# A change to a kernel

A Trainium2 kernel in raw Bass. Each change is traced through the code before it is run; then its result is given, and at the end why.

## The inputs

From the reference program:

~~~python
kernel_name = 'mk_lm_tower_d1_tok_ids256_r4_71a524'
~~~

The reference program's inputs, by name, type and shape:

~~~text
x: int32 [32, 512]
mask_BS_i0_1: int32 [32, 512]
itok_BS_0_299: int32 [32, 512]
L0_tok_skill_w: float32 [21]
L0_tok_skill_b: float32 [21]
L0_tok_att_w: float32 [21]
L0_tok_att_b: float32 [21]
L0_tok_mast_w: float32 [22]
L0_tok_mast_b: float32 [22]
L0_tok_proj_w: float32 [64, 64]
L0_tok_proj_b: float32 [64]
L0_attn_E: float32 [64, 256]
L0_attn_Dx: float32 [256, 64]
L0_attn_Dy: float32 [256, 64]
L0_ffn_gamma: float32 [64]
L0_ffn_beta: float32 [64]
L0_ffn_Wr: float32 [64, 8]
L0_ffn_br: float32 [8]
L0_ffn_W1: float32 [8, 64, 128]
L0_ffn_b1: float32 [8, 128]
L0_ffn_W2: float32 [8, 128, 64]
L0_ffn_b2: float32 [8, 64]
~~~

## The kernel

This version passes the check below. Parts that the changes do not touch are left out, as marked.

~~~python
from contextlib import ExitStack
import numpy as np
import concourse.bass as bass
from concourse import mybir
F32 = mybir.dt.float32
F16 = mybir.dt.float16
BF16 = mybir.dt.bfloat16
I32 = mybir.dt.int32
U32 = mybir.dt.uint32
ALU = mybir.AluOpType
ACT = mybir.ActivationFunctionType
AX_X = mybir.AxisListType.X
P = 128
B, S = 32, 512
C = S // P
J = B * C
D = 64
NS = 256
NK = NS // P
E = 8
HID = 128
# ... lines 22 to 24 left out
NF = 4
# ... lines 26 to 28 left out
EPS = 1e-5
L1_EPS = 1e-12
RSQRT_SEED = float(0x5F3759DF)
OFF = [0, 512, 896, 1152]
WIDE = [S - P * sc for sc in range(C)]
CAUSAL = OFF[-1] + WIDE[-1]
# ... lines 35 to 42 stand in the diff
        self.eng, self.sem, self.base, self.n = eng, sem, base, 0
    def done(self, instruction):
        instruction.then_inc(self.sem, 1)
        self.n += 1
    def last(self):
        self.eng.wait_ge(self.sem, self.base + self.n)
def wait(eng, sem, value):
    if not isinstance(value, int) or value > 0:
        eng.wait_ge(sem, value)
def program(nc, x, r, skill_w, skill_b, att_w, att_b, mast_w, mast_b, proj_w, proj_b, Ea, Dx, Dy, gamma, beta,
            Wr, br, W1, b1, W2, b2, ident, masks, decays, out):
    with ExitStack() as ctx:
        def sb(name, shape, dt=F32):
            return ctx.enter_context(nc.sbuf_tensor(name, shape, dt))
        def sem(name):
            return ctx.enter_context(nc.semaphore(name))
        def scratch(name, shape, dt):
            return nc.dram_tensor(name, shape, dt, kind="Internal").ap()
        bank = [ctx.enter_context(nc.psum_tensor(f"bank{n}", [P, 512], F32)) for n in range(8)]
        skill_row_d = scratch("skill_row_d", (J, P), BF16)
        upd_d = scratch("upd_d", (J, 2, P), F32)
        factor_d = scratch("factor_d", (B, 2, S), F32)
        table_d = scratch("table_d", (NF, PIECES, D + NS), BF16)
        xi, ri = sb("xi", [J, P], I32), sb("ri", [J, P], I32)
        xf, rf = sb("xf", [J, P]), sb("rf", [J, P])
        ident_f, mask_sb = sb("ident_f", [P, P]), sb("mask_sb", [P, 2 * P])
        causal_f = mask_sb[:, P:2 * P]
        ident_h, ident_b = sb("ident_h", [P, P], F16), sb("ident_b", [P, P], BF16)
        upto_b = sb("upto_b", [P, P], BF16)
        dec = sb("dec", [P, 2 * C + E])
# ... lines 73 to 79 left out
        table = sb("table", [NF, D + NS])
        table_c, table_cT = sb("table_c", [NF, D]), sb("table_cT", [D, NF])
        table_m = sb("table_m", [NF, 1])
        table_p = sb("table_p", [NF, PIECES, D + NS], BF16)
# ... lines 84 to 92 stand in the diff
        w1_sb, w1g = sb("w1_sb", [D, E, HID]), sb("w1g", [D, E, HID])
        w1T = sb("w1T", [HID, E, D])
        w1_scale, w1_inv = sb("w1_scale", [HID, E]), sb("w1_inv", [HID, E])
        w1_p = sb("w1_p", [HID, 2, E, 2, D], F16)
        w1k = sb("w1k", [P, 2, E, HID], F16)
# ... lines 98 to 103 left out
        sel = sb("sel", [P, NP, P], F16)
# ... lines 105 to 110 left out
        rstd, u_scale = sb("rstd", [P, J]), sb("u_scale", [P, J])
# ... lines 112 to 118 left out
        same = sb("same", [P, 2, C * (S + P)], BF16)
        def over(array, at, *shape):
            n = int(np.prod(shape))
            flat = array.bitcast(F32)[:, at:at + n]
            return flat.rearrange("p (a b) -> p a b", a=shape[0]) if len(shape) == 2 else flat
        row_u, row_w, row_nz, row_any, row_one, row_d, row_rstd, row_zero = (
            over(skill_rows[0:B, :], n * S, S) for n in range(8))
        parts_flat = feat_parts[:].rearrange("p j n -> p (j n)")
        same_flat = same[:].rearrange("p side n -> p (side n)")
        relu_b = over(parts_flat, 0, NK, S)
# ... lines 129 to 141 stand in the diff
        xc, xc_t = sb("xc", [P, C, D]), sb("xc_t", [P, C, D])
        x_p, xT = sb("x_p", [P, C, 2 * D], F16), sb("xT", [P, S], F16)
        lg, top, top_i = sb("lg", [P, C, E]), sb("top", [P, C, E]), sb("top_i", [P, C, E], U32)
        gap, tanh_g, wgt = sb("gap", [P, C]), sb("tanh_g", [P, C]), sb("wgt", [P, 2, C])
        pick = sb("pick", [P, 2, C, E])
        w_p, wT = sb("w_p", [P, C, P], F16), sb("wT", [P, S], F16)
        wb = over(skill_rows[:], E * S, NP, S)
        hid = over(skill_rows[:], 0, E, S)
        tm = over(skill_rows[:], (E + NP) * S, NP, S)
        half, acc = over(parts_flat, 6 * S, 2, S), over(parts_flat, 8 * S, S)
# ... lines 152 to 165 left out
        parts_in, pe_parts, weights_in = sem("parts_in"), sem("pe_parts"), sem("weights_in")
# ... lines 167 to 169 left out
        feats_in, pe_featT, featT_in = sem("feats_in"), sem("pe_featT"), sem("featT_in")
        pe_h0, pe_g2 = sem("pe_h0"), sem("pe_g2")
        h0_in, sum_a, sum_v, h0_stats = sem("h0_in"), sem("sum_a"), sem("sum_v"), sem("h0_stats")
# ... lines 173 to 193 stand in the diff
        n_bank, h_bank = [mA, mB], [hA, hB]
        tp_h = tp[:, :].bitcast(F16)
# ... lines 196 to 203 stand in the diff
            return ap.unsqueeze(2).to_broadcast([ap.shape[0], ap.shape[1], n])
        def h_of(b):
            return h_all[:, bass.ds(b * C * D, C * D)].rearrange("p (c d) -> p c d", c=C)
        block = ctx.enter_context(nc.Block())
        @block.sync
        def _(sp):
            sp.dma_start(xi[:], x.rearrange("b (c p) -> (b c) p", p=P)).then_inc(ld_x, 16)
            sp.dma_start(ri[:], r.rearrange("b (c p) -> (b c) p", p=P)).then_inc(ld_x, 16)
            sp.dma_start(ident_f[:], ident).then_inc(ld_c, 16)
            sp.dma_start(mask_sb[:], masks).then_inc(ld_c, 16)
            sp.dma_start(dec[:], decays).then_inc(ld_c, 16)
            sp.dma_start(proj_sb[:], proj_w).then_inc(ld_w, 16)
            sp.dma_start(projb[:], proj_b.unsqueeze(0)).then_inc(ld_w, 16)
            sp.wait_ge(zeroed, 1)
            sp.dma_start(s4[0:D3, 0:1], skill_w.unsqueeze(1)).then_inc(ld_w, 16)
            sp.dma_start(s4[D3:2 * D3, 1:2], att_w.unsqueeze(1)).then_inc(ld_w, 16)
            sp.dma_start(s4[2 * D3:D, 2:3], mast_w.unsqueeze(1)).then_inc(ld_w, 16)
            sp.dma_start(s4[0:D3, 3:4], skill_b.unsqueeze(1)).then_inc(ld_w, 16)
            sp.dma_start(s4[D3:2 * D3, 3:4], att_b.unsqueeze(1)).then_inc(ld_w, 16)
            sp.dma_start(s4[2 * D3:D, 3:4], mast_b.unsqueeze(1)).then_inc(ld_w, 16)
# ... lines 224 to 229 left out
            for q in range(4):
                sp.dma_start(skill_rows[:, q * n:(q + 1) * n],
                             rows[:, q * n:(q + 1) * n].to_broadcast([P, n])).then_inc(ld_rows[q], 16)
# ... lines 233 to 250 left out
            def load_factor(b):
                wait(sp, dv_x, 2 * b)
# ... lines 253 to 255 left out
            def store(b):
                sp.wait_ge(dv_out, b + 1)
                sp.dma_start(out[bass.ds(b, 1)].rearrange("o (c p) d -> p (o c) d", p=P), o_sb[:]).then_inc(st_out, 16)
# ... lines 259 to 267 left out
        def _(pool):
            pool.memset(s4[:], 0.0).then_inc(zeroed, 1)
            pool.dma_start(gam2[0:D, :], gamma.unsqueeze(1)).then_inc(ld_w3, 16)
            pool.dma_start(gam2[D:P, :], gamma.unsqueeze(1)).then_inc(ld_w3, 16)
            pool.dma_start(bet[:], beta.unsqueeze(1)).then_inc(ld_w3, 16)
            pool.dma_start(wr_sb[0:D, :], Wr).then_inc(ld_w3, 16)
            pool.dma_start(wr_sb[D:P, :], Wr).then_inc(ld_w3, 16)
            pool.dma_start(br_sb[:], br.unsqueeze(0).to_broadcast([P, E])).then_inc(ld_w3, 16)
# ... lines 276 to 281 left out
            low = sel[0:2 * E, :, :].rearrange("k q (two m) -> k q two m", two=2)
# ... lines 283 to 292 left out
            def centred_input(b):
# ... lines 294 to 296 left out
                wait(pool, po_ub, b)
                pool.tensor_tensor(ub_t[:], h_of(b), wide(mean_h0[:, bass.ds(b * C, C)], D), ALU.subtract)\
                    .then_inc(po_in, 1)
# ... lines 300 to 309 stand in the diff
            def centred(b):
                pool.wait_ge(dv_h, b + 1)
                wait(pool, po_xc, b)
                pool.tensor_tensor(h_scale[:], t_h[:, 2, :], power[:], ALU.pow).then_inc(po_h_scale, 1)
                pool.tensor_tensor(xc_t[:], h_of(b), wide(h_mean[:], D), ALU.subtract).then_inc(po_xt, 1)
                wait(pool, po_xl, b)
                pool.wait_ge(po_h_scale, b + 1)
                pool.wait_ge(po_xt, b + 1)
                pool.tensor_tensor(xc[:], xc_t[:], wide(h_scale[:], D), ALU.mult).then_inc(po_xc, 1)
            def centred_low(b):
                pool.wait_ge(ac_xh, b + 1)
                pool.tensor_tensor(x_p[:, :, D:2 * D], xc[:], x_p[:, :, 0:D], ALU.subtract).then_inc(po_xl, 1)
            def add_pairs(b, n):
                pool.wait_ge(dv_tm, NP * b + 2 * n + 2)
                wait(pool, po_acc, b)
                pool.tensor_tensor(half[:, n, :], tm[:, 2 * n, :], tm[:, 2 * n + 1, :], ALU.add).then_inc(po_half, 1)
            def add_halves(b):
                pool.wait_ge(po_half, 2 * b + 2)
                wait(pool, pe_fold, b)
                pool.tensor_tensor(acc[:], half[:, 0, :], half[:, 1, :], ALU.add).then_inc(po_acc, 1)
            def turn(i, att, res, mlp, done, ahead):
                if done:
                    add_pairs(i - 3, 1)
                if res:
                    z_scale(i - 1)
                if done:
                    add_halves(i - 3)
                if res:
# ... lines 338 to 345 stand in the diff
                    weighted_input(i + 1)
                if mlp:
                    add_pairs(i - 2, 0)
# ... lines 349 to 353 left out
            with pool.Fori(0, B // 2 - 2) as two:
                turn(2 * two + 3, True, True, True, True, True)
                turn(2 * two + 4, True, True, True, True, True)
# ... lines 357 to 362 left out
        def _(act):
            act.dma_start(w1_sb[:], W1.rearrange("e d h -> d e h")).then_inc(ld_w2, 16)
            act.dma_start(b1_sb[:], b1).then_inc(ld_w2, 16)
            act.dma_start(dy_sb[:], Dy.rearrange("(k p) d -> p k d", p=P)).then_inc(ld_w2, 16)
            act.dma_start(e_sb[:], Ea).then_inc(ld_w2, 16)
            act.dma_start(w2_sb[:], W2.rearrange("e h d -> h e d")).then_inc(ld_w2, 16)
            act.dma_start(b2_sb[:], b2.rearrange("(q two) d -> q (two d)", two=2)).then_inc(ld_w2, 16)
            act.wait_ge(ld_c, 48)
            act.activation(tanh_g[:], dec[:, 0:C], ACT.Gelu)
            def group(g, side):
                act.wait_ge(pe_h0, g + 1)
                act.activation(h_all[:, bass.ds(g * GROUP * D, GROUP * D)], h0_bank[side][:, :], ACT.Copy)\
                   .then_inc(h0_in, 1)
                for n in range(GROUP // 2 - 1):
                    act.wait_ge(pe_g2, (GROUP // 2) * g + n + 1)
                    for k in range(2):
                        pre = bank[2 + n][:, k * NS:(k + 1) * NS]
                        act.activation(pre, pre, ACT.Relu,
                                       accum_out=upd_sum[:, bass.ds(g * GROUP + 2 * n + k, 1)]).then_inc(sum_a, 1)
            with act.Fori(0, NG // 2) as pair:
                group(2 * pair, 0)
                group(2 * pair + 1, 1)
            def off_diagonal(b, sc):
                act.wait_ge(dv_diag, C * b + sc + 1)
# ... lines 387 to 400 stand in the diff
                act.activation(x_p[:, :, 0:D], xc[:], ACT.Copy).then_inc(ac_xh, 1)
            def centred_T(b):
                act.wait_ge(pe_xT, b + 1)
                wait(act, pe_hid, E * b)
                wait(act, pe_lg, b)
                act.activation(xT[:], tp_h[:, 0:S], ACT.Copy).then_inc(ac_xT, 1)
# ... lines 407 to 414 left out
            def weights_T(b):
                act.wait_ge(pe_wT2, b + 1)
                wait(act, pe_wb, NP * b)
                act.activation(wT[:], ly_w[:, :], ACT.Copy).then_inc(ac_wT, 1)
            def weights_wide(b, q):
                act.wait_ge(pe_wb, NP * b + q + 1)
                wait(act, dv_tm, NP * b - NP + q + 1)
                act.activation(wb[:, q, :], tp[:, :], ACT.Copy).then_inc(ac_wb, 1)
# ... lines 423 to 429 stand in the diff
                    off_diagonal(i, 0)
                if mlp:
                    tanh(k)
                if att:
                    off_diagonal(i, 1)
                if mlp:
                    gelu(k, 0)
                if mlp:
                    gelu(k, 1)
                if att:
# ... lines 440 to 458 stand in the diff
                    gelu(k, 7)
                    weights_wide(k, 3)
                if res:
                    centred_T(r)
                if att:
                    z_copy(i)
            act.wait_ge(weights_in, 1)
# ... lines 466 to 468 left out
            with act.Fori(0, B // 2 - 2) as two:
                turn(2 * two + 3, True, True, True, True, True)
                turn(2 * two + 4, True, True, True, True, True)
# ... lines 472 to 475 left out
        def _(dve):
            s = Steps(dve, dve_set)
            def op(instruction):
                s.done(instruction)
                s.last()
            def rsqrt(y, v, t, chain):
                chain.done(dve.tensor_scalar(y.bitcast(I32), v.bitcast(I32), -0.5, RSQRT_SEED, ALU.mult, ALU.add))
# ... lines 483 to 506 left out
            dve.tensor_copy(ident_h[:], ident_f[:]).then_inc(ids_ready, 1)
            dve.tensor_copy(ident_b[:], ident_f[:]).then_inc(ids_ready, 1)
# ... lines 509 to 521 left out
            dve.tensor_tensor(right_parts[:, :, 3], feat_t[:], right_parts[:, :, 2], ALU.subtract).then_inc(tok_in, 1)
# ... lines 523 to 527 left out
            op(dve.tensor_reduce(table_m[:], table[:, 0:D], AX_X, ALU.add))
            op(dve.tensor_scalar(table_m[:], table_m[:], 1.0 / D, None, ALU.mult))
            dve.tensor_scalar(table_c[:], table[:, 0:D], table_m[:, 0:1], None, ALU.subtract).then_inc(tab_c_in, 1)
# ... lines 531 to 533 left out
            op(dve.tensor_copy(table[:, D:D + NS], bank[3][0:NF, P:P + NS]))
            op(dve.tensor_copy(table_p[:, 0, :], table[:]))
            op(dve.tensor_tensor(table_r[:], table[:], table_p[:, 0, :], ALU.subtract))
            op(dve.tensor_copy(table_p[:, 1, :], table_r[:]))
            op(dve.tensor_tensor(table_r[:], table_r[:], table_p[:, 1, :], ALU.subtract))
# ... lines 539 to 543 left out
            dve.tensor_scalar(bet_wide[:], bet_wide[:], bet[:, 0:1], None, ALU.add).then_inc(wide_beta, 1)
            op(dve.tensor_scalar(wr_g[:], wr_sb[:], gam2[:, 0:1], None, ALU.mult))
            op(dve.tensor_copy(wr_p[:, 0, :], wr_g[:]))
            op(dve.tensor_tensor(wr_r[:], wr_g[:], wr_p[:, 0, :], ALU.subtract))
            op(dve.tensor_copy(wr_p[:, 1, :], wr_r[:]))
            op(dve.tensor_tensor(wr_p[:, 2, :], wr_r[:], wr_p[:, 1, :], ALU.subtract))
            def power_of_two(scale, inverse):
# ... lines 551 to 563 stand in the diff
            op(dve.tensor_tensor(b1T[:], b1T[:], bank[5][:, 0:E], ALU.add))
            op(dve.tensor_tensor(br_sb[:], br_sb[:], bank[5][:, E:2 * E], ALU.add))
            w1T_ps = bank[6][:, :].rearrange("h (e d) -> h e d", e=E)
            op(dve.tensor_reduce(w1_scale[:], w1T_ps, AX_X, ALU.max, apply_absolute_value=True))
            power_of_two(w1_scale[:], w1_inv[:])
            op(dve.tensor_tensor(w1T[:], w1T_ps, wide(w1_inv[:], D), ALU.mult))
            op(dve.tensor_copy(w1_p[:, 0, :, 0, :], w1T[:]))
            op(dve.tensor_copy(w1_p[:, 0, :, 1, :], w1T[:]))
            op(dve.tensor_tensor(w1_p[:, 1, :, 0, :], w1T[:], w1_p[:, 0, :, 0, :], ALU.subtract))
            dve.tensor_copy(w1_p[:, 1, :, 1, :], w1_p[:, 1, :, 0, :]).then_inc(parts_in, 1)
            op(dve.tensor_copy(eT[:].rearrange("p k d -> p (k d)"), bank[5][:, P:2 * P]))
# ... lines 575 to 585 stand in the diff
                    dve.tensor_scalar(same[:, side, sc * (S + P):(sc + 1) * S],
                                      skill_rows[:, bass.ds(b * S + sc * P, WIDE[sc])],
                                      skill_T[:, bass.ds(b * C + sc, 1)], None, ALU.is_equal).then_inc(same_raw, 1)
                dve.wait_ge(same_raw, C * (b + 1))
                own = same[:, side, :].rearrange("p (c w) -> p c w", c=C)[:, :, 0:P]
                dve.tensor_tensor(own, own, upto_b[:].unsqueeze(1).to_broadcast([P, C, P]), ALU.mult)\
# ... lines 592 to 613 left out
            def cut(source):
                for piece in range(PIECES):
                    at = feat_parts[:, :, NF * piece:NF * (piece + 1)].rearrange("p j f -> p f j")
# ... lines 617 to 630 left out
            def group(g, side):
                dve.wait_ge(h0_in, g + 1)
                wait(dve, h0_stats, g - 1)
                for n in range(GROUP):
                    dve.bn_stats(stat_g[:, side, n, :], h0_bank[side][:, n * D:(n + 1) * D]).then_inc(h0_bn, 1)
                dve.wait_ge(pe_g2, (GROUP // 2) * (g + 1))
                for k in range(2):
                    at = g * GROUP + GROUP - 2 + k
                    pre = bank[5][:, k * NS:(k + 1) * NS]
                    dve.tensor_scalar(pre, pre, 0.0, None, ALU.max, ALU.add,
                                      accum_out=upd_sum[:, bass.ds(at, 1)]).then_inc(sum_v, 1)
                dve.wait_ge(h0_bn, GROUP * (g + 1))
                dve.tensor_copy(stat_h0[:, bass.ds(g * GROUP, GROUP), :], stat_g[:, side]).then_inc(h0_stats, 1)
# ... lines 644 to 669 left out
            dve.tensor_copy(upd_T[:].rearrange("j two p -> j (two p)"), bank[1][:, 0:2 * P]).then_inc(updT_in, 1)
# ... lines 671 to 694 left out
            def scan(b):
                dve.wait_ge(ld_factor, 16 * (b + 1))
                wait(dve, pe_s, C * b)
                wait(dve, dv_y, NK * b)
                for k in range(NK):
                    dve.wait_ge(pe_pre, NK * b + k + 1)
                    dve.scalar_tensor_tensor(relu_b[:, k, :], n_bank[k][:, :], 0.0, factor[:, 1, :], ALU.max, ALU.mult)\
                       .then_inc(dv_relu, 1)
                for k in range(NK):
                    dve.wait_ge(dv_relu, NK * b + k + 1)
                    dve.tensor_tensor_scan(xs[:, k, :], factor[:, 0, :], relu_b[:, k, :], 0.0, ALU.mult, ALU.add)\
                       .then_inc(dv_x, 1)
            def diagonal(b, sc):
                dve.wait_ge(pe_s, C * b + sc + 1)
                wait(dve, pe_a, b)
                dve.tensor_tensor(pm[:, OFF[sc]:OFF[sc] + P], n_bank[sc % 2][:, 0:P], causal_f, ALU.mult)\
                   .then_inc(dv_diag, 1)
            def finish(b):
                dve.wait_ge(pe_fold, b + 1)
                wait(dve, st_out, 16 * b)
                dve.tensor_tensor(o_sb[:], ly_y.rearrange("p (c d) -> p c d", c=C), h_of(b), ALU.add)\
                   .then_inc(dv_out, 1)
# ... lines 717 to 742 stand in the diff
                dve.scalar_tensor_tensor(ys[:, k, :], n_bank[k][:, :], 0.0, xs[:, k, :], ALU.max, ALU.mult)\
                   .then_inc(dv_y, 1)
            def z_stats(b, s):
                dve.wait_ge(ac_z, b + 1)
                for c in range(C):
                    s.done(dve.bn_stats(st_z[:, c, :], z_sb[:, c, :]))
# ... lines 749 to 763 stand in the diff
                    h = h_all[:, bass.ds(b * C * D + c * D, D)]
                    s.done(dve.scalar_tensor_tensor(h, z_sb[:, c, :], t_z[:, 3, c:c + 1], h, ALU.mult, ALU.add))
            def h_stats(b, s):
                s.last()
                dve.nop().then_inc(dv_passed, 1)
                for c in range(C):
                    s.done(dve.bn_stats(st_h[:, c, :], h_all[:, bass.ds(b * C * D + c * D, D)]))
            def h_halves(b, s):
                s.last()
                wait(dve, po_xc, b)
                halves(st_h, t_h[:, 0, :], t_h[:, 1, :], s)
                s.done(dve.tensor_tensor(t_h[:, 3, :], st_h[:, :, 1], st_h[:, :, 4], ALU.add))
            def h_parts(b, s):
# ... lines 777 to 779 left out
                s.done(dve.tensor_scalar(w, w, (1.0 + EPS) / D, EPS * EPS, ALU.mult, ALU.add))
                s.done(dve.tensor_scalar(h_mean[:], t_h[:, 3, :], 0.5, None, ALU.mult))
            def h_var(b, s):
                s.last()
                dve.scalar_tensor_tensor(t_h[:, 2, :], t_h[:, 0, :], 1.0 + EPS, t_h[:, 1, :], ALU.mult, ALU.add)\
                   .then_inc(dv_h, 1)
# ... lines 786 to 797 left out
            def which(b, s):
                s.last()
                dve.tensor_tensor(gap[:], top[:, :, 0], top[:, :, 1], ALU.subtract).then_inc(dv_gap, 1)
# ... lines 801 to 807 left out
            def softmax(b, s):
                dve.wait_ge(ac_tanh, b + 1)
                s.done(dve.tensor_scalar(wgt[:, 0, :], tanh_g[:], 0.5, 0.5, ALU.mult, ALU.add))
                s.done(dve.tensor_scalar(wgt[:, 1, :], tanh_g[:], -0.5, 0.5, ALU.mult, ALU.add))
            def place(b, s):
                s.last()
                s.done(dve.tensor_tensor(pick[:].rearrange("p k c e -> p (k c) e"),
                                         pick[:].rearrange("p k c e -> p (k c) e"),
                                         wide(wgt[:].rearrange("p k c -> p (k c)"), E), ALU.mult))
            def merge(b, s):
                s.last()
                s.done(dve.tensor_tensor(pick[:, 0], pick[:, 0], pick[:, 1], ALU.add))
# ... lines 820 to 825 left out
            def weight_low(b, s):
                s.last()
                dve.tensor_tensor(w_p[:, :, E:2 * E], pick[:, 0], w_p[:, :, 0:E], ALU.subtract).then_inc(dv_w, 1)
            def weigh(b, q):
                dve.wait_ge(pe_zz, NP * b + q + 1)
                dve.wait_ge(ac_wb, NP * b + q + 1)
                wait(dve, po_acc, b)
                dve.scalar_tensor_tensor(tm[:, q, :], zb[:, :], b2_pair[:, q:q + 1], wb[:, q, :], ALU.add, ALU.mult)\
# ... lines 834 to 840 stand in the diff
                    if mlp:
                        of_router(k, m)
                    if res:
                        of_norm(r, n)
                if att:
                    diagonal(i, 0)
                if mlp:
                    which(k, m)
                if res:
                    z_var(r, n)
                if mlp:
                    one_hot(k, m)
                if att:
                    diagonal(i, 1)
                if mlp:
                    softmax(k, m)
                if res:
                    residual(r, n)
                if mlp:
                    place(k, m)
                if att:
                    diagonal(i, 2)
                if res:
                    h_stats(r, n)
                if mlp:
                    merge(k, m)
                if att:
                    diagonal(i, 3)
                if res:
                    h_halves(r, n)
                if mlp:
                    weight_high(k, m)
                if res:
                    h_parts(r, n)
                if mlp:
# ... lines 876 to 899 stand in the diff
            turn(2, True, True, True, False, True)
            with dve.Fori(0, B // 2 - 2) as two:
                turn(2 * two + 3, True, True, True, True, True)
                turn(2 * two + 4, True, True, True, True, True)
# ... lines 904 to 908 left out
        def _(pe):
            pe.wait_ge(ld_c, 48)
            pe.wait_ge(ints_f, 2)
            pe.transpose(bank[1][:, 0:P], xf[:], ident_f[:])
            pe.transpose(bank[1][:, P:2 * P], rf[:], ident_f[:]).then_inc(pe_tok_T, 1)
            pe.wait_ge(ld_w, 16 * 9)
            pe.transpose(bank[2][0:D, 0:D], proj_sb[:], ident_f[0:D, 0:D])
            for k in range(NK):
                last = pe.transpose(bank[2][0:D, D + k * P:D + (k + 1) * P], dx_sb[:, k, :], ident_f[:])
# ... lines 918 to 923 left out
            pe.transpose(bank[3][0:D, D:D + NF], table_c[:], ident_f[0:NF, 0:NF]).then_inc(pe_tabT, 1)
            pe.wait_ge(tabT_in, 1)
            pe.matmul(bank[3][0:NF, P:P + NS], table_cT[:], dxT[:], start=True, stop=True).then_inc(pe_g, 1)
# ... lines 927 to 930 left out
                pe.matmul(bank[5][:, e:e + 1], w1_sb[:, e, :], bet[:], start=True, stop=True)
            pe.matmul(bank[5][:, E:2 * E], bet_wide[:], wr_sb[0:D, :], start=True, stop=True)
            pe.transpose(bank[5][:, 16:24], b1_sb[:], ident_f[0:E, 0:E])
# ... lines 934 to 939 stand in the diff
            last.then_inc(pe_bias, 1)
# ... lines 941 to 952 stand in the diff
                for tc in range(C):
                    for sc in range(tc + 1):
                        at = sc * S + P * tc
                        last = pe.matmul(bank[0][:, bass.ds((b * C + tc) * 4, 4)], same[:, side, at:at + P],
                                         right_parts[:, bass.ds(b * C + sc, 1), :].rearrange("p o k -> p (o k)"),
                                         start=(sc == 0), stop=(sc == tc))
# ... lines 959 to 963 left out
            def features(g, side):
                wait(pe, featT_in, g - 1)
                for n in range(GROUP):
                    last = pe.transpose(feat_bank[side][:, :].bitcast(BF16)[:, n * P:(n + 1) * P],
                                        feat_parts[:, bass.ds(g * GROUP + n, 1), :].rearrange("p o k -> p (o k)"),
                                        ident_b[:])
                last.then_inc(pe_featT, 1)
            def group(g, side):
                pe.wait_ge(featT_in, g + 1)
                wait(pe, h0_bn, GROUP * (g - 1))
                for n in range(GROUP):
                    last = pe.matmul(h0_bank[side][:, n * D:(n + 1) * D], feat_k[:, bass.ds((g * GROUP + n) * P, P)],
# ... lines 976 to 989 left out
            pe.wait_ge(weights_in, 1)
# ... lines 991 to 1005 left out
            pe.transpose(bank[1][:, 0:P], upd_sum[:], ident_f[:])
            pe.transpose(bank[1][:, P:2 * P], rstd[:], ident_f[:]).then_inc(pe_updT, 1)
            def update(b):
                for k in range(NK):
                    wait(pe, dv_y, NK * b + (k + 1 - NK))
                    pe.matmul(n_bank[k][:, :], table_k[:, D + k * P:D + (k + 1) * P],
                              feat_k[:, bass.ds(b * S, S)], start=True, stop=True).then_inc(pe_pre, 1)
            def scores(b, sc):
                if sc == 0:
                    pe.wait_ge(dv_x, NK * (b + 1))
                if sc >= 2:
                    pe.wait_ge(dv_diag, C * b + sc - 1)
                    pe.wait_ge(ac_off, (C - 1) * b + sc - 1)
                for k in range(NK):
                    last = pe.matmul(n_bank[sc % 2][:, 0:WIDE[sc]], xs[:, k, sc * P:(sc + 1) * P],
                                     xs[:, k, sc * P:S], start=(k == 0), stop=(k == NK - 1))
                last.then_inc(pe_s, 1)
# ... lines 1023 to 1056 stand in the diff
            def centred_T(b):
                pe.wait_ge(po_xl, b + 1)
                wait(pe, ac_wb, NP * b)
# ... lines 1060 to 1072 stand in the diff
                                     wr_p[:].rearrange("p k e -> p (k e)"), start=True, stop=True)
                last.then_inc(pe_lg, 1)
            def hidden(b, e):
                pe.wait_ge(ac_xT, b + 1)
                wait(pe, ac_gelu, E * b + e - 1)
                pe.matmul(h_bank[e % 2][:, :], w1k[:, 0, e, :], xT[:], start=True, stop=False)
                pe.matmul(h_bank[e % 2][:, :], w1k[:, 1, e, :], xT[:], start=False, stop=True).then_inc(pe_hid, 1)
            def expert_out(b, q):
                pe.wait_ge(ac_gelu, E * b + 2 * q + 2)
                wait(pe, dv_tm, NP * b + q)
                pe.matmul(zb[0:D, :], w2_sb[:, 2 * q, :], hid[:, 2 * q, :], start=True, stop=True)
                pe.matmul(zb[D:P, :], w2_sb[:, 2 * q + 1, :], hid[:, 2 * q + 1, :], start=True, stop=True)\
                  .then_inc(pe_zz, 1)
            def weights_T(b):
                pe.wait_ge(dv_w, b + 1)
                wait(pe, dv_out, b - 1)
                for c in range(C):
                    last = pe.transpose(ly_w[:, c * P:(c + 1) * P], w_p[:, c, :], ident_h[:])
                last.then_inc(pe_wT2, 1)
            def weights_wide(b, q):
                if q == 0:
                    pe.wait_ge(ac_wT, b + 1)
                wait(pe, ac_wb, NP * b + q)
                pe.matmul(tp[:, :], sel[:, q, :], wT[:], start=True, stop=True).then_inc(pe_wb, 1)
            def fold(b):
                pe.wait_ge(po_acc, b + 1)
                if isinstance(b, int):
                    pe.wait_ge(ac_wT, min(b + 2, B))
                else:
                    pe.wait_ge(ac_wT, b + 2)
# ... lines 1103 to 1106 left out
            def turn(i, att, res, mlp, done, ahead):
                r, k = i - 1, i - 2
                if att:
                    scores(i, 0)
                if mlp:
                    hidden(k, 0)
                if att:
                    scores(i, 1)
                if mlp:
                    hidden(k, 1)
                if att:
                    scores(i, 2)
                    scores(i, 3)
                if mlp:
                    hidden(k, 2)
                if att:
                    values(i)
                if mlp:
# ... lines 1125 to 1161 stand in the diff
            turn(0, True, False, False, False, True)
            turn(1, True, True, False, False, True)
            turn(2, True, True, True, False, True)
            with pe.Fori(0, B // 2 - 2) as two:
                turn(2 * two + 3, True, True, True, True, True)
                turn(2 * two + 4, True, True, True, True, True)
# ... lines 1168 to 1174 left out
def constants():
    row, col = np.arange(P)[:, None], np.arange(P)[None, :]
    t = (np.arange(P)[:, None] + P * np.arange(C)[None, :]).astype(np.float64)
    decays = np.concatenate([DECAY ** (-1.0 - t), EPS * DECAY ** (-2.0 * t), np.tile(np.arange(E), (P, 1))], axis=1)
# ... lines 1179 to 1196 left out
~~~

## The check

Each version is built for the chip and then run in the instruction-level simulator with its race detector on. The run must end, and the outputs must be finite and agree with the reference within bounds. A version can fail by a data race, a semaphore race, a deadlock, NaN or inf, wrong values, a read of memory that it has not written, or a refusal by the build. The simulator fills memory that was never written with NaN and refuses most reads of bytes that still belong to an earlier tile.

## Change 1, to the kernel above

~~~diff
--- before.py
+++ after.py
@@ -35,8 +35,7 @@
 GROUP = 8
 NG = J // GROUP
 EXP_MASK = 0x7F800000
-N_ATT = 12
-N_RES = 22
+N_RES = 23
 N_MLP = 16
 class Steps:
     def __init__(self, eng, sem, base=0):
@@ -84,9 +83,7 @@
         table_r = sb("table_r", [NF, D + NS])
         table_k = sb("table_k", [P, D + NS], BF16)
         dx_sb, dxT = sb("dx_sb", [P, NK, D]), sb("dxT", [D, NS])
-        dy_sb, dy_scale = sb("dy_sb", [P, NK, D]), sb("dy_scale", [P, 2 * NK])
-        dy_p = sb("dy_p", [P, 2, NK, 2, D], F16)
-        dyT = sb("dyT", [P, 2, NS], F16)
+        dy_sb, dyT = sb("dy_sb", [P, NK, D]), sb("dyT", [P, P])
         e_sb, eT, e_mean = sb("e_sb", [D, NS]), sb("eT", [P, NK, D]), sb("e_mean", [P, NK])
         gam2, bet = sb("gam2", [P, 1]), sb("bet", [D, 1])
         bet_wide = sb("bet_wide", [D, P])
@@ -129,13 +126,12 @@
         factor = over(same_flat, 0, 2, S)
         xs = over(parts_flat, 2 * S, NK, S)
         pm = over(parts_flat, 9 * S, CAUSAL)
-        ub, ub_t = over(same_flat, 2 * S, C, D), over(same_flat, 2 * S + C * D, C, D)
-        st_a, t_a = sb("st_a", [P, C, 6]), sb("t_a", [P, 4, C])
-        an = sb("an", [P, C, D])
-        a_p, aT = sb("a_p", [P, C, 2 * D], F16), sb("aT", [P, S], F16)
+        ub, ub_t = over(same_flat, 2 * S, C, 2 * D), over(same_flat, 2 * S + 2 * C * D, C, D)
+        aT, a_sq, ones_d = sb("aT", [P, S]), sb("a_sq", [P, S]), sb("ones_d", [P, 1])
         ys = over(parts_flat, 4 * S, NK, S)
         power = sb("power", [P, C])
-        z_sb = over(same_flat, 2 * S + 2 * C * D, C, D)
+        zv_sb, eps_a = sb("zv_sb", [P, C * D + C]), sb("eps_a", [P, C])
+        z_sb, var_a = zv_sb[:, 0:C * D].rearrange("p (c d) -> p c d", c=C), zv_sb[:, C * D:C * D + C]
         st_z, t_z = sb("st_z", [P, C, 6]), sb("t_z", [P, 4, C])
         st_h, t_h = sb("st_h", [P, C, 6]), sb("t_h", [P, 4, C])
         h_mean, h_scale = sb("h_mean", [P, C]), sb("h_scale", [P, C])
@@ -173,21 +169,21 @@
         h0_bn, parts_zeroed = sem("h0_bn"), sem("parts_zeroed")
         upd_in, pe_updT, updT_in = sem("upd_in"), sem("pe_updT"), sem("updT_in")
         factors_in, scales_in = sem("factors_in"), sem("scales_in")
-        pe_pre, pe_s, pe_a, pe_aT, pe_y, pe_z = (sem("pe_pre"), sem("pe_s"), sem("pe_a"), sem("pe_aT"), sem("pe_y"),
-                                                 sem("pe_z"))
+        pe_pre, pe_s, pe_a, pe_y, pe_var, pe_z = (sem("pe_pre"), sem("pe_s"), sem("pe_a"), sem("pe_y"), sem("pe_var"),
+                                                  sem("pe_z"))
         pe_xT, pe_lg, pe_hid, pe_zz, pe_wT2, pe_wb, pe_fold = (
             sem("pe_xT"), sem("pe_lg"), sem("pe_hid"), sem("pe_zz"), sem("pe_wT2"), sem("pe_wb"), sem("pe_fold"))
-        ac_off, ac_ah, ac_aT, ac_xh, ac_xT = sem("ac_off"), sem("ac_ah"), sem("ac_aT"), sem("ac_xh"), sem("ac_xT")
+        ac_off, ac_aT, ac_sq, ac_xh, ac_xT = sem("ac_off"), sem("ac_aT"), sem("ac_sq"), sem("ac_xh"), sem("ac_xT")
         ac_gelu, ac_tanh, ac_wT, ac_wb = sem("ac_gelu"), sem("ac_tanh"), sem("ac_wT"), sem("ac_wb")
         ac_z = sem("ac_z")
-        dv_x, dv_diag, dv_an, dv_y, dv_h = sem("dv_x"), sem("dv_diag"), sem("dv_an"), sem("dv_y"), sem("dv_h")
+        dv_x, dv_diag, dv_y, dv_h = sem("dv_x"), sem("dv_diag"), sem("dv_y"), sem("dv_h")
         dv_relu = sem("dv_relu")
         dv_gap, dv_w, dv_tm, dv_out, dv_lg = sem("dv_gap"), sem("dv_w"), sem("dv_tm"), sem("dv_out"), sem("dv_lg")
         dv_var_z = sem("dv_var_z")
-        att_steps, res_steps, mlp_steps = sem("att_steps"), sem("res_steps"), sem("mlp_steps")
+        res_steps, mlp_steps = sem("res_steps"), sem("mlp_steps")
         pool_steps = sem("pool_steps")
         dv_passed = sem("dv_passed")
-        po_in, po_ub, po_al, po_xt, po_xc = sem("po_in"), sem("po_ub"), sem("po_al"), sem("po_xt"), sem("po_xc")
+        po_in, po_ub, po_xt, po_xc = sem("po_in"), sem("po_ub"), sem("po_xt"), sem("po_xc")
         po_xl, po_half, po_acc = sem("po_xl"), sem("po_half"), sem("po_acc")
         po_z_scale, po_h_scale = sem("po_z_scale"), sem("po_h_scale")
         mA, mB, tp, az, hA, hB, zb, ly = bank
@@ -196,8 +192,7 @@
         ly_lg = ly[:, 0:C * PIECES * E]
         ly_w = ly[:, 256:512].bitcast(F16)
         ly_y = ly[:, 256:512]
-        az_a = az[:, 0:C * D].rearrange("p (c d) -> p c d", c=C)
-        az_z = az[:, C * D:2 * C * D].rearrange("p (c d) -> p c d", c=C)
+        az_zv = az[:, 0:C * D + C]
         feat_bank, h0_bank = [bank[0], bank[6]], [bank[1], bank[7]]
         counts = bank[0][:, :].rearrange("p (j k) -> p j k", k=4)
         def wide(ap, n):
@@ -300,10 +295,10 @@
             def weighted_input(b):
                 wait(pool, pe_a, b)
                 pool.wait_ge(po_in, b + 1)
-                pool.tensor_tensor(ub[:], ub_t[:], wide(u_scale[:, bass.ds(b * C, C)], D), ALU.mult).then_inc(po_ub, 1)
-            def attn_low(b):
-                pool.wait_ge(ac_ah, b + 1)
-                pool.tensor_tensor(a_p[:, :, D:2 * D], an[:], a_p[:, :, 0:D], ALU.subtract).then_inc(po_al, 1)
+                pool.tensor_tensor(ub.rearrange("p c (two d) -> p c two d", two=2),
+                                   ub_t.unsqueeze(2).to_broadcast([P, C, 2, D]),
+                                   u_scale[:, bass.ds(b * C, C)].unsqueeze(2).unsqueeze(3).to_broadcast([P, C, 2, D]),
+                                   ALU.mult).then_inc(po_ub, 1)
             def z_scale(b):
                 pool.wait_ge(dv_var_z, b + 1)
                 pool.tensor_tensor(t_z[:, 3, :], t_z[:, 2, :], power[:], ALU.pow).then_inc(po_z_scale, 1)
@@ -338,8 +333,6 @@
                     centred(i - 1)
                 if ahead:
                     centred_input(i + 1)
-                if att:
-                    attn_low(i)
                 if res:
                     centred_low(i - 1)
                 if ahead:
@@ -387,14 +380,13 @@
                 wait(act, pe_a, b)
                 act.activation(pm[:, OFF[sc] + P:OFF[sc] + WIDE[sc]], n_bank[sc % 2][:, P:WIDE[sc]], ACT.Copy)\
                    .then_inc(ac_off, 1)
-            def attn_high(b):
-                act.wait_ge(dv_an, b + 1)
-                wait(act, pe_aT, b)
-                act.activation(a_p[:, :, 0:D], an[:], ACT.Copy).then_inc(ac_ah, 1)
             def attn_T(b):
-                act.wait_ge(pe_aT, b + 1)
+                act.wait_ge(pe_a, b + 1)
                 wait(act, pe_y, NK * b)
-                act.activation(aT[:], ly_w[:, :], ACT.Copy).then_inc(ac_aT, 1)
+                act.activation(aT[:], az[:, :], ACT.Copy).then_inc(ac_aT, 1)
+            def attn_square(b):
+                wait(act, pe_var, b)
+                act.activation(a_sq[:], az[:, :], ACT.Square).then_inc(ac_sq, 1)
             def centred_high(b):
                 act.wait_ge(po_xc, b + 1)
                 wait(act, pe_xT, b)
@@ -423,7 +415,7 @@
             def z_copy(b):
                 act.wait_ge(pe_z, b + 1)
                 wait(act, dv_h, b)
-                act.activation(z_sb[:], az_z, ACT.Copy).then_inc(ac_z, 1)
+                act.activation(zv_sb[:], az_zv, ACT.Copy).then_inc(ac_z, 1)
             def turn(i, att, res, mlp, done, ahead):
                 r, k = i - 1, i - 2
                 if att:
@@ -440,19 +432,20 @@
                     off_diagonal(i, 2)
                 if mlp:
                     gelu(k, 2)
+                if att:
+                    attn_T(i)
+                if mlp:
                     weights_T(k)
                     gelu(k, 3)
+                if att:
+                    attn_square(i)
+                if mlp:
                     weights_wide(k, 0)
-                if att:
-                    attn_high(i)
                 if res:
                     centred_high(r)
                 if mlp:
                     weights_wide(k, 1)
                     gelu(k, 4)
-                if att:
-                    attn_T(i)
-                if mlp:
                     gelu(k, 5)
                     gelu(k, 6)
                     weights_wide(k, 2)
@@ -551,13 +544,7 @@
                 op(dve.tensor_scalar(scale, scale, 1e-30, None, ALU.max))
                 op(dve.tensor_scalar(scale.bitcast(I32), scale.bitcast(I32), EXP_MASK, None, ALU.bitwise_and))
                 op(dve.reciprocal(inverse, scale))
-            op(dve.tensor_reduce(dy_scale[:, 0:NK], dy_sb[:], AX_X, ALU.max, apply_absolute_value=True))
-            power_of_two(dy_scale[:, 0:NK], dy_scale[:, NK:2 * NK])
-            op(dve.tensor_tensor(dy_sb[:], dy_sb[:], wide(dy_scale[:, NK:2 * NK], D), ALU.mult))
-            op(dve.tensor_copy(dy_p[:, 0, :, 0, :], dy_sb[:]))
-            op(dve.tensor_copy(dy_p[:, 0, :, 1, :], dy_sb[:]))
-            op(dve.tensor_tensor(dy_p[:, 1, :, 0, :], dy_sb[:], dy_p[:, 0, :, 0, :], ALU.subtract))
-            op(dve.tensor_copy(dy_p[:, 1, :, 1, :], dy_p[:, 1, :, 0, :]))
+            op(dve.memset(ones_d[:], 0.5 / D))
             dve.wait_ge(pe_bias, 1)
             op(dve.tensor_copy(b1T[:], bank[5][:, 16:24]))
             op(dve.tensor_copy(b2_pair[:], bank[5][:, 24:24 + NP]))
@@ -575,11 +562,10 @@
             op(dve.tensor_reduce(e_mean[:], eT[:], AX_X, ALU.add))
             op(dve.tensor_scalar(e_mean[:], e_mean[:], 1.0 / D, None, ALU.mult))
             op(dve.tensor_tensor(eT[:], eT[:], wide(e_mean[:], D), ALU.subtract))
-            op(dve.tensor_tensor(eT[:], eT[:], wide(dy_scale[:, 0:NK], D), ALU.mult))
+            op(dve.tensor_copy(dyT[:], bank[4][:, 0:P]))
             dve.wait_ge(pe_parts, 1)
             op(dve.tensor_copy(w1k[:, 0].rearrange("p e h -> p (e h)"), bank[2][:, :].bitcast(F16)))
-            op(dve.tensor_copy(w1k[:, 1].rearrange("p e h -> p (e h)"), bank[3][:, :].bitcast(F16)))
-            dve.tensor_copy(dyT[:].rearrange("p k n -> p (k n)"), bank[4][:, 0:NS].bitcast(F16)).then_inc(weights_in, 1)
+            dve.tensor_copy(w1k[:, 1].rearrange("p e h -> p (e h)"), bank[3][:, :].bitcast(F16)).then_inc(weights_in, 1)
             def equal(b, side):
                 wait(dve, pe_counts, b - 1)
                 for sc in range(C):
@@ -717,26 +703,6 @@
             def halves(st, t, w, s):
                 s.done(dve.tensor_tensor(t, st[:, :, 1], st[:, :, 4], ALU.subtract))
                 s.done(dve.tensor_tensor(w, st[:, :, 2], st[:, :, 5], ALU.add))
-            def attn_scale(b, s):
-                t, v, q, w = t_a[:, 0, :], t_a[:, 1, :], t_a[:, 2, :], t_a[:, 3, :]
-                dve.wait_ge(pe_a, b + 1)
-                for c in range(C):
-                    s.done(dve.bn_stats(st_a[:, c, :], az_a[:, c, :]))
-                s.last()
-                halves(st_a, t, w, s)
-                s.last()
-                s.done(dve.scalar_tensor_tensor(t, t, 0.25, t, ALU.mult, ALU.mult))
-                s.done(dve.scalar_tensor_tensor(w, w, 1.0 / D, dec[:, C:2 * C], ALU.mult, ALU.add))
-                s.last()
-                s.done(dve.tensor_tensor(v, t, w, ALU.add))
-                s.last()
-                s.done(dve.tensor_scalar(q.bitcast(I32), v.bitcast(I32), -0.5, RSQRT_SEED, ALU.mult, ALU.add))
-                s.last()
-                wait(dve, po_al, b)
-                dve.tensor_tensor(an[:], az_a, wide(q, D), ALU.mult).then_inc(dv_an, 1)
-                s.done(dve.tensor_tensor(t, q, q, ALU.mult))
-                s.last()
-                s.done(dve.scalar_tensor_tensor(v, t, EPS, v, ALU.mult, ALU.mult))
             def gate(b, k):
                 dve.wait_ge(pe_y, NK * b + k + 1)
                 wait(dve, pe_z, b)
@@ -749,15 +715,15 @@
             def z_halves(b, s):
                 s.last()
                 halves(st_z, t_z[:, 0, :], t_z[:, 1, :], s)
+                s.done(dve.tensor_tensor(eps_a[:], var_a, dec[:, C:2 * C], ALU.add))
             def z_parts(b, s):
                 s.last()
-                dve.wait_ge(att_steps, N_ATT * (b + 1))
                 t, w = t_z[:, 0, :], t_z[:, 1, :]
                 s.done(dve.scalar_tensor_tensor(t, t, 0.25, t, ALU.mult, ALU.mult))
-                s.done(dve.scalar_tensor_tensor(w, w, 1.0 / D, t_a[:, 1, :], ALU.mult, ALU.add))
+                s.done(dve.scalar_tensor_tensor(w, w, 1.0 / (D * EPS), eps_a[:], ALU.mult, ALU.add))
             def z_var(b, s):
                 s.last()
-                dve.tensor_tensor(t_z[:, 2, :], t_z[:, 0, :], t_z[:, 1, :], ALU.add).then_inc(dv_var_z, 1)
+                dve.scalar_tensor_tensor(t_z[:, 2, :], t_z[:, 1, :], EPS, t_z[:, 0, :], ALU.mult, ALU.add).then_inc(dv_var_z, 1)
             def residual(b, s):
                 dve.wait_ge(po_z_scale, b + 1)
                 for c in range(C):
@@ -834,7 +800,6 @@
                    .then_inc(dv_tm, 1)
             def turn(i, att, res, mlp, done, ahead):
                 r, k = i - 1, i - 2
-                a = Steps(dve, att_steps, N_ATT * i)
                 n = Steps(dve, res_steps, N_RES * r)
                 m = Steps(dve, mlp_steps, N_MLP * k)
                 for of_router, of_norm in ((logit_sum, z_stats), (logit_bias, z_halves), (largest, z_parts)):
@@ -876,24 +841,21 @@
                     weight_low(k, m)
                 if res:
                     h_var(r, n)
-                if att:
-                    attn_scale(i, a)
                 if mlp:
                     weigh(k, 0)
+                if att:
+                    gate(i, 0)
+                    gate(i, 1)
                 if done:
                     finish(i - 3)
                 if mlp:
                     weigh(k, 1)
-                if att:
-                    gate(i, 0)
-                    gate(i, 1)
-                if mlp:
-                    weigh(k, 2)
                 if ahead:
                     scan(i + 1)
                 if mlp:
+                    weigh(k, 2)
                     weigh(k, 3)
-                assert a.n in (0, N_ATT) and n.n in (0, N_RES) and m.n in (0, N_MLP), (a.n, n.n, m.n)
+                assert n.n in (0, N_RES) and m.n in (0, N_MLP), (n.n, m.n)
             scan(0)
             turn(0, True, False, False, False, True)
             turn(1, True, True, False, False, True)
@@ -934,6 +896,7 @@
             pe.transpose(bank[5][:, 24:24 + NP], b2_sb[:], ident_f[0:NP, 0:NP])
             for k in range(NK):
                 pe.transpose(bank[5][:, P + k * D:P + (k + 1) * D], e_sb[:, k * P:(k + 1) * P], ident_f[0:D, 0:D])
+            pe.transpose(bank[4][:, 0:P], dy_sb[:].rearrange("p k d -> p (k d)"), ident_f[:])
             pe.wait_ge(gammas_in, 1)
             for e in range(E):
                 last = pe.transpose(bank[6][:, e * D:(e + 1) * D], w1g[:, e, :], ident_f[0:D, 0:D])
@@ -941,12 +904,8 @@
             pe.wait_ge(parts_in, 1)
             for part in range(2):
                 for e in range(E):
-                    pe.transpose(bank[2 + part][:, :].bitcast(F16)[:, e * P:(e + 1) * P],
-                                 w1_p[:, part, e].rearrange("h u d -> h (u d)"), ident_h[:])
-                for k in range(NK):
-                    at = (part * NK + k) * P
-                    last = pe.transpose(bank[4][:, :].bitcast(F16)[:, at:at + P],
-                                        dy_p[:, part, k].rearrange("n u d -> n (u d)"), ident_h[:])
+                    last = pe.transpose(bank[2 + part][:, :].bitcast(F16)[:, e * P:(e + 1) * P],
+                                        w1_p[:, part, e].rearrange("h u d -> h (u d)"), ident_h[:])
             last.then_inc(pe_parts, 1)
             def count(b, side):
                 pe.wait_ge(same_in, b + 1)
@@ -1023,34 +982,29 @@
             def values(b):
                 pe.wait_ge(po_ub, b + 1)
                 wait(pe, ac_z, b)
-                for tc in range(C):
-                    pe.wait_ge(dv_diag, C * b + tc + 1)
-                    if tc:
-                        pe.wait_ge(ac_off, (C - 1) * b + tc)
-                    for sc in range(tc + 1):
-                        at = OFF[sc] + P * (tc - sc)
-                        last = pe.matmul(az[:, tc * D:(tc + 1) * D], pm[:, at:at + P], ub[:, sc, :],
-                                         start=(sc == 0), stop=(sc == tc))
+                for sc in range(C):
+                    pe.wait_ge(dv_diag, C * b + sc + 1)
+                    if sc < C - 1:
+                        pe.wait_ge(ac_off, (C - 1) * b + sc + 1)
+                    last = pe.matmul(az[:, sc * P:S], ub[:, sc, :], pm[:, OFF[sc]:OFF[sc] + WIDE[sc]],
+                                     start=(sc == 0), stop=(sc == C - 1))
                 last.then_inc(pe_a, 1)
-            def attn_T(b):
-                pe.wait_ge(po_al, b + 1)
-                pe.wait_ge(ac_ah, b + 1)
-                wait(pe, ac_wT, b - 1)
-                wait(pe, dv_out, b - 2)
-                for c in range(C):
-                    last = pe.transpose(ly_w[:, c * P:(c + 1) * P], a_p[:, c, :], ident_h[:])
-                last.then_inc(pe_aT, 1)
             def y_core(b):
                 pe.wait_ge(ac_aT, b + 1)
                 for k in range(NK):
-                    pe.matmul(n_bank[k][:, :], dyT[:, 0, k * P:(k + 1) * P], aT[:], start=True, stop=False)
-                    pe.matmul(n_bank[k][:, :], dyT[:, 1, k * P:(k + 1) * P], aT[:], start=False, stop=True)\
+                    pe.matmul(n_bank[k][:, :], dyT[k * D:(k + 1) * D, :], aT[k * D:(k + 1) * D, :], start=True, stop=True)\
                       .then_inc(pe_y, 1)
+            def attn_var(b):
+                pe.wait_ge(ac_sq, b + 1)
+                for c in range(C):
+                    last = pe.matmul(az[:, C * D + c:C * D + c + 1], a_sq[:, c * P:(c + 1) * P], ones_d[:],
+                                     start=True, stop=True)
+                last.then_inc(pe_var, 1)
             def z_out(b, chunks):
                 pe.wait_ge(dv_y, NK * (b + 1))
                 for c in chunks:
                     for k in range(NK):
-                        last = pe.matmul(az[:, (C + c) * D:(C + c + 1) * D], ys[:, k, c * P:(c + 1) * P], eT[:, k, :],
+                        last = pe.matmul(az[:, c * D:(c + 1) * D], ys[:, k, c * P:(c + 1) * P], eT[:, k, :],
                                          start=(k == 0), stop=(k == NK - 1))
                 if c == C - 1:
                     last.then_inc(pe_z, 1)
@@ -1060,13 +1014,10 @@
                 for c in range(C):
                     last = pe.transpose(tp_h[:, c * P:(c + 1) * P], x_p[:, c, :], ident_h[:])
                 last.then_inc(pe_xT, 1)
-            def logits(b, att):
+            def logits(b):
                 pe.wait_ge(ac_xT, b + 1)
-                if att:
-                    pe.wait_ge(ac_aT, b + 2)
-                else:
-                    pe.wait_ge(ac_wT, b)
-                    pe.wait_ge(dv_out, b - 1)
+                wait(pe, ac_wT, b)
+                wait(pe, dv_out, b - 1)
                 n = PIECES * E
                 for c in range(C):
                     last = pe.matmul(ly[:, c * n:(c + 1) * n], xT[:, c * P:(c + 1) * P],
@@ -1125,37 +1076,39 @@
                     weights_T(k)
                     hidden(k, 3)
                     expert_out(k, 0)
+                if att:
+                    y_core(i)
+                if mlp:
                     weights_wide(k, 0)
                 if done:
                     fold(i - 3)
                 if mlp:
                     hidden(k, 4)
                     weights_wide(k, 1)
+                if att:
+                    attn_var(i)
+                if mlp:
                     hidden(k, 5)
-                if att:
-                    attn_T(i)
-                if mlp:
                     expert_out(k, 1)
+                if ahead:
+                    update(i + 1)
+                if mlp:
                     hidden(k, 6)
-                if att:
-                    y_core(i)
-                if mlp:
                     weights_wide(k, 2)
+                if att:
+                    z_out(i, range(0, C // 2))
+                if res:
+                    centred_T(r)
+                if mlp:
                     hidden(k, 7)
                     expert_out(k, 2)
+                if att:
+                    z_out(i, range(C // 2, C))
+                if mlp:
                     weights_wide(k, 3)
-                if ahead:
-                    update(i + 1)
-                if att:
-                    z_out(i, range(0, C // 2))
-                if res:
-                    centred_T(r)
-                if att:
-                    z_out(i, range(C // 2, C))
-                if mlp:
                     expert_out(k, 3)
                 if res:
-                    logits(r, att)
+                    logits(r)
             pe.wait_ge(sel_ready, 1)
             pe.wait_ge(updT_in, 1)
             update(0)
~~~

### Trace

1. The hunks, in order.
   - N_ATT goes and N_RES becomes 23.
   - dy_scale and dy_p go; dyT becomes F32 [P, P].
   - ub widens to C×2D, and ub_t shifts. aT is F32; a_sq, ones_d, zv_sb and eps_a are new.
   - Semaphores pe_aT, ac_ah, dv_an, po_al and att_steps go; pe_var and ac_sq come.
   - az_zv covers az columns 0..259.
   - Pool writes ub twice over, and attn_low goes.
   - ACT loses attn_high, reads az directly and gains attn_square; z_copy copies 260 columns, and the ACT turn order changes.
   - DVE setup drops the Dy scaling and moves weights_in. attn_scale goes, z_halves/z_parts/z_var change, and the turn order changes.
   - PE transposes dy_sb into bank[4]; values is transposed; y_core uses two row halves; attn_var is new; z_out moves to columns 0..255; logits has new waits. In its turn y_core, update, z_out and centred_T move.

2. Overlays. `same` is 2·4·640 BF16 elements, which is 2560 F32. factor takes 0..1023, ub takes 1024..1535, and ub_t takes 1536..1791. These do not overlap and stay inside. zv_sb has its own allocation, so that region closes.

3. Step count. z_stats gives 4; z_halves now 2 + 1; z_parts 2. z_var increments dv_var_z and not the chain, before and after. One added `s.done` moves 22 to 23, matching N_RES.

4. Setup. Is dyT right and written in time? The transpose of `p (k d)` puts Dy for chunk k at partitions k·64..k·64+63. It is issued before `last.then_inc(pe_bias, 1)`, and DVE copies bank[4] after `dve.wait_ge(pe_bias, 1)`. That op completes before the instruction carrying weights_in, and PE waits for weights_in. The wait for the dy_sb load lies in left-out lines; its neighbour transposes read e_sb, b1_sb and b2_sb from the same load stream, b2_sb being the last of it. ones_d is a waited op too.

5. values. For sc = 0 the matmul writes az 0..511 with start. sc = 1, 2, 3 add at 128.., 256.., 384... Waits are dv_diag 4b+sc+1 and ac_off 3b+sc+1 for sc < 3, so each pm strip is complete. The output is a-transposed on both partition halves. y_core contracts 64 rows at base 0 into n_bank[0] and at base 64 into n_bank[1]. The Trainium skill's PSUM page forbids different row tiles in one bank at once; these are two banks.

6. az sharing. ACT reads az in attn_T after pe_a b+1, then in attn_square. PE's first later write to az is attn_var, after `pe.wait_ge(ac_sq, b + 1)`, and y_core has already waited for ac_aT. z_out follows in PE order, z_copy waits for pe_z, and values(b+1) waits for ac_z. a_sq reuse is held by pe_var, aT by pe_y. No collision remains in this bank.

7. Values. ub is centred over d, so the mean of a is zero and 0.5/D summed over 128 duplicated rows is the variance. eps_a = var + dec, and z_parts then z_var give w/D + EPS·eps_a + t²/4. That is the earlier expression multiplied through by the removed scale. It agrees.

8. logits(b), b = i-1, writes bank ly. `wait(pe, dv_out, b - 1)` needs i-2, that is finish(i-3), which reads ly_y. `wait(pe, ac_wT, b)` needs i-1, the copy of weights_T(i-2). Both readers are fenced. At b = 0 both waits drop out, with nothing earlier in ly for them to protect.

9. update moved earlier: update(i+1), k needs dv_y 2i+1+k, which gate(i, k) supplies. In the new DVE order gate(i, ·) follows only weigh(k, 0), which needs pe_zz 4k+1 and ac_wb 4k+1. PE issues expert_out(k, 0) and weights_wide(k, 0) before update. No cycle there.

10. centred_T moved. The new PE turn for i ≥ 2 reads, in order: weights_wide(k, 2), z_out first half, `centred_T(r)`, hidden(k, 7), expert_out(k, 2), z_out second half, weights_wide(k, 3). PE's centred_T is untouched and says `pe.wait_ge(po_xl, b + 1)` and `wait(pe, ac_wb, NP * b)`. Can ac_wb reach NP·b at that place?
    NP is 4: weigh and weights_wide run q = 0..3, and add_pairs(b, 1) waits for dv_tm NP·b+4.
    - Turn 1: r = 0, the value is 0 and the wait is skipped. No mlp work.
    - Turn 2: r = 1, k = 0. The wait is ac_wb ≥ 4. ac_wb is incremented only by ACT's weights_wide, whose q-th copy does `act.wait_ge(pe_wb, NP * b + q + 1)`. PE has issued q = 0, 1, 2, so pe_wb is 3 and ac_wb can reach 3 at most. The fourth comes from PE's weights_wide(0, 3), which sits behind centred_T(1) on the same queue.

11. Does anything else raise ac_wb or pe_wb? ACT's weights_wide and PE's weights_wide are the only incrementing lines printed, one per call. In the old order weights_wide(k, 3) came before centred_T(r), so the count reached 4(k+1) = 4r. PE runs its instruction stream in order, and a blocked wait holds what is behind it.
    A middle turn i = 10 gives the same: wait 36, reachable 4·8+3 = 35. Turn 32, r = 31, k = 30: wait 124, reachable 123.

12. Consequence. PE stops in turn 2 at centred_T(1). ACT stops at weights_wide(0, 3) on pe_wb ≥ 4, or earlier at gelu(0, 7), whose hidden(0, 7) is also behind the block. DVE stops once weigh(0, 2) lacks pe_zz 3, since expert_out(0, 2) is behind it. Nothing else supplies the fourth increment.

13. Weighing. Data movement, az sharing, ly waits and arithmetic all close. The single fault is the one-short count in turn 2, certain on every schedule and before any output is stored. The forecast is a deadlock, PE waiting on ac_wb ≥ 4 while ACT waits for work queued behind that wait.

Verdict before the run: it deadlocks (chance of passing: 3 in 100).

### Result

The version deadlocked.

~~~text
DeadlockException: Deadlock detected!
simulate(): machine quiescent with 15 timeline(s) still parked — deadlock:
  Core 0: PE waits for ACT, ACT waits for PE.
  The program has branches, so an instruction said to be still to come may never run.
  Core 0: PE is stuck at I-3706 (Matmult, kernel.py:1015): ac_wb (Sem181) is 3 and must be >= 4. ACT I-647 (Activation, kernel.py:414) would add 1, but comes 1 instruction after I-645, where ACT is stuck; 20 more instructions would add to it.
  Core 0: ACT is stuck at I-645 (Activation, kernel.py:402): pe_hid (Sem168) is 7 and must be >= 8. PE I-3713 (Matmult, kernel.py:1030) would add 1, but comes 6 instructions after I-3706, where PE is stuck; 40 more instructions would add to it.
  Core 0: DVE is stuck at I-2199 (EventSemaphore, just before kernel.py:799): pe_zz (Sem169) is 2 and must be >= 3. PE I-3717 (Matmult, kernel.py:1035
~~~

## Trying a fix

Step 10 found it: PE's I-3706 needs `ac_wb` at 4 and finds 3; step 12 covers ACT, with `pe_hid` 7 of 8. `weights_wide(k, 3)` must precede `centred_T(r)`. Moving the latter keeps the wait, which protects `tp`, and the earlier `y_core` and `update`.

~~~diff
--- before.py
+++ after.py
@@ -1098,6 +1098,4 @@
                 if att:
                     z_out(i, range(0, C // 2))
-                if res:
-                    centred_T(r)
                 if mlp:
                     hidden(k, 7)
@@ -1107,4 +1105,7 @@
                 if mlp:
                     weights_wide(k, 3)
+                if res:
+                    centred_T(r)
+                if mlp:
                     expert_out(k, 3)
                 if res:
~~~

PE now issues `hidden(k, 7)` and `weights_wide(k, 3)` before the wait, so ACT can pass `gelu(k, 7)` and bring `ac_wb` to 4(k+1) = 4r. ACT also copies these two uses of `tp` in that order. Turns with `done` never ran, so a hidden race around `ly` or a numerical bound could still show; the printed waits there close. Chance of passing: 88 in 100.

The patched version passed the check.

The run confirms that the cycle is gone and that turns with `done`, none of which the first run completed, end with values in bounds; the patched version was not run on a chip. The patch cures the fault and leaves each wait in place. It gives up issuing `centred_T(r)` between the two `z_out` halves. Moving that second half as well, to just behind the moved `centred_T(r)`, should also leave no cycle; no run tested that, or any hunk alone.

## Why change 1 failed

The rule comes from the code and the message: an increment that depends on work queued behind the wait that needs it, on the same in-order engine, never comes. The kernel before the change had the same wait, but issued `hidden(k, 7)` and `weights_wide(k, 3)` ahead of `centred_T(r)`. A chip would hang too: the Trainium skill's page on debugging hangs names unsatisfiable semaphore waits as a cause (not run).

The trace in hindsight. The forecast was right, by the true cause, and step 10 decided it.

Step 12 leaves open where ACT stops, and the first place it names, "weights_wide(0, 3) on pe_wb ≥ 4", is not reached. ACT's `gelu(0, 7)` comes first and `hidden(0, 7)` is blocked, so ACT stops there. The step's alternative was the right one, and its DVE stop is confirmed.

Step 9's "follows only weigh(k, 0)" holds among the `weigh` calls alone; `softmax`, `h_var` and others also precede `gate`.

Step 7's "multiplied through by the removed scale" has the direction wrong: the old code scaled `az_a` by `q`, so the new sum is the old one divided by the square of `q`.

Step 4 leaned on a left-out wait for `dy_sb`. The patched version keeps that setup and the arithmetic of steps 5 to 7, so its pass supports them.

To carry over. When calls are reordered on one in-order engine, recompute, for each wait whose place among the calls changed, the count reachable without the work queued behind it, and follow the other engine's order too, since here ACT's `weights_wide(k, 3)` also depended on `hidden(k, 7)` through `gelu(k, 7)`.
